# A change to a kernel

A Trainium2 kernel in raw Bass. Each change is traced through the code before it is run; then its result is given, and at the end why.

## The inputs

The reference program's inputs, by name, type and shape:

~~~text
x: float32 [16, 1024, 128]
adj: int32 [16, 1024, 1024]
L0_gnn_kernel_1: float32 [128, 256]
L0_gnn_bias_1: float32 [256]
L0_gnn_gamma_1: float32 [256]
L0_gnn_beta_1: float32 [256]
L0_gnn_kernel_2: float32 [256, 128]
L0_gnn_bias_2: float32 [128]
L0_gnn_gamma_2: float32 [128]
L0_gnn_beta_2: float32 [128]
L1_gnn_W: float32 [128, 128]
L1_gnn_a: float32 [256]
L2_gnn_a_0: float32 [128, 1]
L2_gnn_a_1: float32 [128, 1]
L2_gnn_a_2: float32 [128, 1]
L2_gnn_a_3: float32 [128, 1]
L3_gnn_W: float32 [128, 128]
L3_gnn_a: float32 [256, 1]
~~~

## The kernel

This version passes the check below. Parts that the changes do not touch are left out, as marked.

~~~python
import numpy as np
import concourse.bass as bass
from concourse import mybir
from contextlib import ExitStack
def gnn_stack_kernel(nc, x_in, adj, k1, b1, g1, be1, k2, b2, g2, be2,
                     w_l1, a_l1, a2_0, a2_1, a2_2, a2_3, w_l3, a_l3, out):
    fp32, i32 = mybir.dt.float32, mybir.dt.int32
    fp16, bf16, u8 = mybir.dt.float16, mybir.dt.bfloat16, mybir.dt.uint8
    fp8 = mybir.dt.float8e4
    EDGE, EDGE_VALUE, EDGES = 8, 2.0 ** -6, 0x08080808
    ALU = mybir.AluOpType
    ACT = mybir.ActivationFunctionType
    AXX = mybir.AxisListType.X
    P = 128
    B, N, D = x_in.shape
    T = N // P
    C0 = k1.shape[1]
    O2 = C0 // P
    HALF = 512
    CH = N // HALF
    NT = B * T
    LN_EPS, BN_EPS, SLOPE = 1e-5, 1e-3, 0.2
# ... lines 23 to 26 left out
    w_dram = nc.dram_tensor("w_scratch", (B, N, N), fp32).ap()
    y_dram = nc.dram_tensor("y_scratch", (B, T, P, O2, P), fp32).ap()
    pT_dram = nc.dram_tensor("pT_scratch", (B, P, N), fp32).ap()
    ctx = ExitStack()
    with ctx:
# ... lines 32 to 43 left out
        ident = sb("ident", [P, P])
# ... lines 45 to 60 left out
        ps = ctx.enter_context(nc.psum_tensor("ps", [P, 8, HALF], fp32))
# ... lines 62 to 71 left out
        loads1 = [(w1_sb[:, :], w_l1), (w3_sb[:, :], w_l3),
                  (a1_sb[:, :], a_l1.rearrange("(o p) -> p o", p=P)),
                  (a3_sb[:, :], a_l3.rearrange("(o p) k -> p (o k)", p=P))] \
            + [(a2_sb[:, k:k + 1], a) for k, a in enumerate((a2_0, a2_1, a2_2, a2_3))]
        loads0 = [(k1_sb[:, :], k1), (k2_sb[:, :, :], k2.rearrange("(o p) d -> p o d", p=P)),
                  (b1_sb[:, :], b1.rearrange("(o p) -> p o", p=P)), (g1_sb[:, :], g1.rearrange("(o p) -> p o", p=P)),
                  (be1_sb[:, :], be1.rearrange("(o p) -> p o", p=P)),
                  (b2_sb[:, :], b2.rearrange("(p o) -> p o", o=1)), (g2_sb[:, :], g2.rearrange("(p o) -> p o", o=1)),
                  (be2_sb[:, :], be2.rearrange("(p o) -> p o", o=1))]
# ... lines 81 to 86 stand in the diff
        X0W = 2 * P + 1
        GW = P + 1
        k1T = sb("k1T", [P, O2, P], stack=store_ctx)
# ... lines 90 to 92 left out
        whT_s = sb("whT_s", [P, HALF], stack=store_ctx)
        AB = 3
        with ExitStack() as a_ctx:
# ... lines 96 to 123 left out
            with nc.allow_non_contiguous_dma("small weight vectors"), nc.Block() as block:
# ... lines 125 to 136 left out
                def _(pool):
# ... lines 138 to 140 left out
                    for h in range(2):
                        cs = slice(h * HALF, (h + 1) * HALF)
                        for r in range(T):
                            pool.dma_start(adj_b[:, 0, r, cs], adj[0, r * P:r * P + P, cs]).then_inc(a_adj_in[0][r] if h else a_adj_half[r], 16)
                        if h == 0:
                            pool.memset(ident[:, :], 0.0).then_inc(ident_zero, 1)
                            pool.memset(mhalf[:, :], -0.5)
                            pool.wait_ge(ident_zero, 1)
                            pool.affine_select(out=ident[:, :], in_=ident[:, :], compare_op=ALU.not_equal, fill=1.0,
# ... lines 150 to 158 left out
                def _(dve):
# ... lines 160 to 170 left out
                    def shifts(b):
                        dve.wait_ge(a_rstd, b + 1)
                        nc.vector.scalar_tensor_tensor(sf_a[:, :], mv_a[:, :, 0], -1.0, rs_a[:, :], ALU.mult, ALU.mult)
                        dve.drain()
# ... lines 175 to 192 left out
                    def graph(b):
                        more = b + 1 < B
                        for c in range(T):
# ... lines 196 to 200 left out
                            if more and c == 3:
                                shifts(b + 1)
# ... lines 203 to 216 left out
                    nc.vector.tensor_copy(ident_bf[:, :], ident[:, :]).then_inc(a_ident_bf, 1)
# ... lines 218 to 220 left out
                    shifts(0)
# ... lines 222 to 228 left out
                def _(act):
# ... lines 230 to 232 left out
                    def keep_whT(b, h):
# ... lines 234 to 237 left out
                        nc.scalar.copy(whT_s[:, :], psWT[:, h * HALF:(h + 1) * HALF]).then_inc(a_whT_kept, 1)
                        act.wait_ge(a_whT_kept, n + 1)
                        act.dma_start(whT_dram[b, :, h * HALF:(h + 1) * HALF], whT_s[:, :]).then_inc(a_whT_out, 16)
                    for b in range(B):
                        for c in range(T):
                            n = b * T + c
                            act.wait_ge(a_turned, n + 1)
                            nc.scalar.activation(edges[:, b, c, :], psT[c % 2], ACT.Square, scale=EDGE_VALUE ** 0.5, saturate=False,
# ... lines 246 to 316 left out
        a_rep = sb("a_rep", [P, 4, P], side="right")
# ... lines 318 to 344 left out
        def first_norm_pe(pe):
            pe.wait_ge(m_eg, 1)
            nc.tensor.transpose(ps[0:1, 0, 0:P], eg[:, P:GW], ident[:, :]).then_inc(m_row_made, 1)
# ... lines 348 to 354 left out
            nc.tensor.transpose(ps[0:1, 7, 0:P], a2_sb[:, 0:1], ident[:, :]).then_inc(c_arow_made, 1)
# ... lines 356 to 370 left out
            nc.tensor.matmul(ps[:, 7, 2 * P:4 * P], w3T[:, :], a_rep[:, 2:4, :], start=True, stop=True).then_inc(v_made, 1)
# ... lines 372 to 456 left out
        with ExitStack() as b_ctx:
# ... lines 458 to 470 left out
            with nc.Block() as block:
                @block.sync
                def _(sp):
# ... lines 474 to 480 left out
                    def save(b, par):
                        sp.dma_start(maskT_dram[b], maskT[:, b, :, :]).then_inc(b_mask_out[par], 16)
                        sp.wait_ge(b_pT, b + 1)
                        sp.dma_start(pTf_dram[bass.ds(b, 1)].rearrange("a p n -> (a p) n"), pT_b[:, par, :]).then_inc(b_pT_out[par], 16)
                    for k in range(0, B // 2 - 1):
                        for par in range(2):
                            load(k * 2 + 2 + par, par)
                            save(k * 2 + par, par)
# ... lines 489 to 496 left out
                    for par in range(2):
                        save(B - 2 + par, par)
# ... lines 499 to 502 left out
                def _(dve):
                    def graph(b, par, fresh):
# ... lines 505 to 507 left out
                        nc.vector.tensor_tensor(row[:, :, :], psR.rearrange("p (t d) -> p t d", t=T),
                                                c_rep[:, :].unsqueeze(1).to_broadcast([P, T, P]), ALU.add)
# ... lines 510 to 512 left out
                        nc.vector.tensor_tensor(row[:, :, :], row[:, :, :],
                                                rdg_b[:, :].unsqueeze(2).to_broadcast([P, T, P]), ALU.mult)
# ... lines 515 to 521 left out
                    def stats(b, par):
                        dve.wait_ge(b_pT, b + 1)
                        for c in range(CH):
                            last = nc.vector.bn_stats(stats_2[:, bass.ds(b * CH + c, 1), :].rearrange("p a s -> p (a s)"),
                                                      pT_b[:, par, c * HALF:(c + 1) * HALF])
# ... lines 527 to 553 left out
                def _(act):
# ... lines 555 to 559 left out
                    def people(b, par, k, fresh):
# ... lines 561 to 564 left out
                        nc.scalar.activation(pT_b[:, par, :], psP[par], ACT.Identity, bias=b2_sb[:, 0:1],
                                             scale=1.0 / (RSCALE * EDGE_VALUE)).then_inc(b_pT, 1)
# ... lines 567 to 579 left out
                def _(pe):
                    def rows(b, par, k, fresh):
                        pe.wait_ge(b_whT_in[par], (k + 1) * 16)
                        if not fresh:
                            pe.wait_ge(b_row, b)
                        for t in range(T):
                            last = nc.tensor.matmul(psR[:, t * P:t * P + P], whT_b[:, par, t * P:t * P + P], k12[:, :],
                                                    start=True, stop=True)
                        last.then_inc(b_row_made, 1)
                    def product(b, par, fresh):
# ... lines 590 to 592 left out
                        for c in range(CH):
                            for t in range(T):
                                for part in (row_hi, row_lo):
                                    last = nc.tensor.matmul(psP[par][:, c * HALF:(c + 1) * HALF], part[:, par, t, :],
                                                            edges[:, b, t, c * HALF:(c + 1) * HALF],
# ... lines 598 to 601 left out
                    rows(0, 0, 0, True)
                    later_weights_pe(pe)
                    rows(1, 1, 0, False)
                    product(0, 0, True)
                    rows(2, 0, 1, False)
                    product(1, 1, True)
                    rows(3, 1, 1, False)
                    for k in range(1, B // 2 - 1):
                        for par in range(2):
                            product(k * 2 + par, par, False)
                            rows(k * 2 + 2 + par, par, k + 1, False)
# ... lines 613 to 617 left out
        with ExitStack() as c_ctx:
            def sbc(name, shape, dt=fp32):
                return sb(name, shape, dt, c_ctx)
            def csem(name):
                return stage_sem(name)
# ... lines 623 to 628 stand in the diff
            xB = [sbc(f"xB{k}", [P, T, P]) for k in range(2)]
            xC = [sbc(f"xC{k}", [P, T, P]) for k in range(3)]
            hN, hT = sbc("hN", [P, T, P]), sbc("hT_c", [P, N])
            hP = {x: sbc(f"hP_{x}", [P, T, PW]) for x in cases}
# ... lines 633 to 639 left out
            cols = {x: sbc(f"cols_{x}", [P, T, 2]) for x in cases}
            peak = {x: sbc(f"peak_{x}", [P, 1]) for x in cases}
            te, us = {x: sbc(f"te_{x}", [P, T]) for x in cases}, {x: sbc(f"us_{x}", [P, T]) for x in cases}
            least = {x: sbc(f"least_{x}", [P, T]) for x in cases}
            rec = {x: sbc(f"rec_{x}", [P, T]) for x in "ABC"}
# ... lines 645 to 651 stand in the diff
                S["A", n] = csem(f"A_{n}")
            S["A", "q_in"], S["A", "x_in"], S["B", "ring"] = q_in, x_in, off_in
            S["C", "quo_exp"] = csem("C_quo_exp")
            for n in ("var", "rstd", "shift", "h", "hT_made", "ahi", "lo", "gram", "kept", "lrelu", "exps", "turned", "low", "up", "tile", "rec", "quo", "done"):
                S["B", n] = csem(f"B_{n}")
            S["C", "out"] = [csem(f"C_out{k}") for k in range(3)]
# ... lines 658 to 668 left out
            LAST = {"A": ps[:, 7, :], "C": ps[:, 3, :]}
            TOPS = {x: LAST[x][:, 0:P] for x in cases}
# ... lines 671 to 673 left out
            TURNED = [(1, 0), (0, 0), (1, 0), (0, 0), (0, HALF), (1, 0), (1, HALF)]
# ... lines 675 to 677 left out
            with nc.Block() as block:
                @block.sync
                def _(sp):
                    def load_mask(x, b, p):
                        if b * PAIRS + p >= 2:
                            sp.wait_ge(S[x, "wts"], (b * PAIRS + p - 1) * 2)
                        sp.dma_start(ring[x][:, 2 * (p % 2):2 * (p % 2) + 2, :], maskT_dram[b, :, 2 * p:2 * p + 2, :]) \
                            .then_inc(S[x, "ring"][p % 2], 16)
                    def load_off(b, h):
                        if b > 0:
# ... lines 688 to 693 stand in the diff
                        sp.dma_start(qT[:, :], pTf_dram[b]).then_inc(S["A", "q_in"], 16)
                    def load_x(b):
                        if b > 1:
                            sp.wait_ge(S["A", "done"], (b - 1) * 2)
                        sp.dma_start(xA[b % 2][:, :, :], x_v[b]).then_inc(S["A", "x_in"][b % 2], 16)
                    def save(b):
                        sp.wait_ge(S["C", "done"], b + 1)
                        sp.dma_start(out_v[b], xC[b % 3][:, :, :]).then_inc(S["C", "out"][b % 3], 16)
                    for i in range(-1, B + 2):
# ... lines 703 to 708 stand in the diff
                            load_mask("C", i - 2, 2)
                            load_mask("C", i - 2, 3)
                        if 0 < i < B:
                            load_off(i, 0)
# ... lines 713 to 726 stand in the diff
                @block.gpsimd
                def _(pool):
# ... lines 729 to 731 left out
                    def upper(b, k):
# ... lines 733 to 738 left out
                        w = wts["B"][:, k, k * P:N]
                        pool.tensor_tensor(w, w, off_fp8[:, k, k * P:N], ALU.mult).then_inc(S["B", "up"], 1)
# ... lines 741 to 754 left out
                def _(dve):
# ... lines 756 to 764 left out
                    def shifts(x, b):
                        dve.wait_ge(S[x, "rstd"], b + 1)
                        nc.vector.scalar_tensor_tensor(sf_c[x][:, :], mv_c[x][:, :, 0], -1.0, rs_c[x][:, :], ALU.mult,
                                                       ALU.mult).then_inc(S[x, "shift"], 1)
                    def columns(x, b):
                        dve.wait_ge(S[x, "wh_made"], b + 1)
# ... lines 771 to 775 left out
                    def exponents(x, b):
# ... lines 777 to 779 left out
                        nc.vector.tensor_scalar(us[x][:, :], cols[x][:, :, 1], top[:, 0:1], US_MAX, ALU.add, ALU.min).then_inc(S[x, "us"], 1)
                        nc.vector.tensor_scalar(te[x][:, :], cols[x][:, :, 0], top[:, 0:1], None, ALU.subtract).then_inc(S[x, "te"], 1)
                    def lowest(x):
                        nc.vector.tensor_tensor(rec_top[:, 3, :], rec_top[:, 3, :], least[x][:, :], ALU.max)
                    def factors(x, b):
                        dve.wait_ge(S[x, "exp"], b + 1)
                        for banks, places, tiles in GROUPS:
                            a, t = banks.stop - banks.start, places.stop
                            e = hP[x][:, tiles, P:PW].rearrange("p (a t) d -> p a t d", a=a)
                            last = nc.vector.tensor_tensor(hP[x][:, tiles, 0:P].rearrange("p (a t) d -> p a t d", a=a),
                                                           VALUES[x][:, banks, places, 0:P], e.to_broadcast([P, a, t, P]), ALU.mult)
                        last.then_inc(S[x, "prod"], 1)
                        lowest(x)
                    def weights(x, b, j):
                        if j % 2 == 0:
# ... lines 795 to 801 stand in the diff
                        dve.wait_ge(S["B", "kept"], b * T + j + 1)
                        w = wts["B"][:, j, j * P:N]
                        nc.vector.scalar_tensor_tensor(w, w, SLOPE, w, ALU.mult, ALU.max).then_inc(S["B", "lrelu"], 1)
                    def lower(b, k):
# ... lines 806 to 810 left out
                        nc.vector.tensor_tensor(wts["B"][:, k + 1:T, ks], turned(k).rearrange("p (t q) -> p t q", q=P),
                                                off_fp8[:, k + 1:T, ks], ALU.mult).then_inc(S["B", "low"], 1)
                    def shares(x, b, m):
                        dve.wait_ge(S[x, "tile"], b * T + 2 * m + 2)
                        r = rec[x][:, 2 * m:2 * m + 2]
                        nc.vector.tensor_scalar(r.unsqueeze(2), Q_SLOTS[m % 2][:, :, P:PW], TINY, None, ALU.max)
                        dve.drain()
                        nc.vector.reciprocal(r, r).then_inc(S[x, "rec"], 1)
                    def add(x, b, h, new, old):
                        ts = slice(h * T // 2, (h + 1) * T // 2)
                        dve.wait_ge(S[x, "quo"], b * PARTS + (h + 1) * PARTS // 2)
                        nc.vector.tensor_tensor(new[:, ts, :], new[:, ts, :], old[:, ts, :], ALU.add).then_inc(S[x, "done"], 1)
                    def highest_share(x, k):
                        dve.drain()
                        nc.vector.tensor_tensor(rec_top[:, k, :], rec_top[:, k, :], rec[x][:, :], ALU.max)
# ... lines 826 to 831 left out
                    def run(i):
                        AA, GW, CA, nextA, post = 0 <= i < B, 1 <= i <= B, 2 <= i <= B + 1, i + 1 < B, 3 <= i <= B + 2
                        old = xC[(i - 3) % 3] if post else None
# ... lines 835 to 837 left out
                        def elu_positive():
                            dve.wait_ge(S["C", "quo"], (i - 2) * PARTS)
                            nc.vector.scalar_tensor_tensor(old[:, :, :], quo[:, :, :], 0.0, old[:, :, :], ALU.max, ALU.add)
                        def elu_negative():
                            dve.drain()
                            dve.wait_ge(S["C", "quo_exp"], i - 2)
                            nc.vector.scalar_tensor_tensor(old[:, :, :], elu[:, :, :], 1.0, old[:, :, :], ALU.min,
                                                           ALU.add).then_inc(S["C", "done"], 1)
# ... lines 846 to 851 stand in the diff
                        if post:
                            highest_share("C", 2)
                        if post and not GW:
                            elu_positive()
                        if GW:
                            leaky(i - 1, 1)
                        if CA:
# ... lines 859 to 862 left out
                        if CA:
                            factors("C", i - 2)
                        if GW:
                            leaky(i - 1, 3)
                            leaky(i - 1, 4)
# ... lines 868 to 876 stand in the diff
                            lower(i - 1, 1)
                            weights("C", i - 2, 2)
                            lower(i - 1, 2)
                            weights("C", i - 2, 3)
                            lower(i - 1, 3)
                            lower(i - 1, 4)
                            elu_negative()
                            weights("C", i - 2, 4)
                            lower(i - 1, 5)
                            lower(i - 1, 6)
                            for j in range(5, T):
                                weights("C", i - 2, j)
                            shares("C", i - 2, 0)
                            shares("C", i - 2, 1)
                            shares("B", i - 1, 0)
                            shares("B", i - 1, 1)
# ... lines 893 to 895 left out
                            shares("B", i - 1, 2)
                            shares("B", i - 1, 3)
# ... lines 898 to 902 left out
                            shares("C", i - 2, 2)
                            shifts("C", i - 1)
                            return
                        if nextA:
# ... lines 907 to 912 left out
                        if nextA:
                            dve.drain()
                            stats("A", newA, 0)
                        if AA:
                            shares("A", i, 0)
                        if GW:
                            lower(i - 1, 1)
                        if nextA:
                            stats("A", newA, 1)
                            moments("A")
                        if AA:
                            shares("A", i, 1)
                        if GW:
                            lower(i - 1, 2)
                        if CA:
                            weights("C", i - 2, 0)
# ... lines 929 to 931 left out
                        if AA:
                            shares("A", i, 2)
                            add("A", i, 0, newB, oldB)
                        if nextA:
                            shifts("A", i + 1)
                        if GW:
# ... lines 938 to 944 stand in the diff
                        if AA:
                            shares("A", i, 3)
                        if CA:
                            weights("C", i - 2, 3)
                        if AA:
# ... lines 950 to 953 left out
                        if GW:
                            shares("B", i - 1, 0)
                        if AA:
                            stats("B", newB, 1)
                            moments("B")
                        if CA:
                            weights("C", i - 2, 4)
                        if AA:
                            shifts("B", i)
                        if nextA:
                            columns("A", i + 1)
                        if CA:
                            weights("C", i - 2, 5)
                        if GW:
                            shares("B", i - 1, 1)
                        if nextA:
# ... lines 970 to 972 left out
                        if CA:
                            weights("C", i - 2, 6)
                        if GW:
# ... lines 976 to 991 stand in the diff
                            dve.drain()
                            stats("C", newC, 0)
                        if CA:
                            shares("C", i - 2, 0)
                        if GW:
# ... lines 997 to 1017 stand in the diff
                        run(i)
                @block.scalar
                def _(act):
                    def normed(x, b, src, h):
# ... lines 1022 to 1024 left out
                            act.wait_ge(S["B", "tile"], (b - 1) * T)
                        for t in range(h * T // 2, (h + 1) * T // 2):
                            if x == "B":
                                last = nc.scalar.activation(hV[b % 2][:, t, 0:P], src[:, t, :], ACT.Relu, bias=sf_c[x][:, t:t + 1],
                                                            scale=rs_c[x][:, t:t + 1])
                            else:
                                last = nc.scalar.activation(hN[:, t, :], src[:, t, :], ACT.Identity, bias=sf_c[x][:, t:t + 1],
                                                            scale=rs_c[x][:, t:t + 1])
                        if h == 1:
                            last.then_inc(S[x, "h"], 1)
                    def relu_hT(x, b, other, used):
                        act.wait_ge(S[x, "hT_made"], b + 1)
                        if used > 0:
                            act.wait_ge(S[other, "wh_made"], used)
                        nc.scalar.activation(hT[:, :], TURNS[x], ACT.Relu).then_inc(S[x, "hT"], 1)
                    def exps(x, b):
                        act.wait_ge(S[x, "te"], b + 1)
                        if b > 0:
                            act.wait_ge(S[x, "tile"], b * T)
# ... lines 1044 to 1055 stand in the diff
                        for t in range(h * T // 2, (h + 1) * T // 2):
                            last = nc.scalar.mul(hP[x][:, t, 0:P], VALUES[x][:, t // 3, t % 3, 0:P], hP[x][:, t, P:PW])
                        if h == 1:
                            last.then_inc(S[x, "prod"], 1)
                    def keep_scores(b, j):
                        act.wait_ge(S["B", "gram"], b * T + j + 1)
                        if j == 0 and b > 0:
                            act.wait_ge(S["B", "tile"], b * T)
                        nc.scalar.copy(wts["B"][:, j, j * P:N], P_SLOTS[j % 2][:, j * P:N]).then_inc(S["B", "kept"], 1)
                    def score_exps(b, j):
                        act.wait_ge(S["B", "lrelu"], b * T + j + 1)
                        w = wts["B"][:, j, j * P:N]
                        nc.scalar.activation(w, w, ACT.Exp, bias=shiftB[:, 0:1]).then_inc(S["B", "exps"], 1)
                    def scaled(x, b, m):
                        act.wait_ge(S[x, "rec"], b * PARTS + m + 1)
                        if m == 0 and x == "A" and b > 1:
                            act.wait_ge(S["B", "done"], (b - 1) * 2)
                        if m == 0 and x == "B" and b > 2:
                            act.wait_ge(S["C", "out"][b % 3], b // 3 * 16)
                        if m == 0 and x == "C" and b > 0:
                            act.wait_ge(S["C", "done"], b)
                        new = {"A": xB[b % 2], "B": xC[b % 3], "C": quo}[x]
                        for c in (2 * m, 2 * m + 1):
                            last = nc.scalar.mul(new[:, c, :], Q_SLOTS[m % 2][:, c % 2, 0:P], rec[x][:, c:c + 1])
                        last.then_inc(S[x, "quo"], 1)
                    def quotient_exps(b):
                        act.wait_ge(S["C", "quo"], (b + 1) * PARTS)
                        nc.scalar.activation(elu[:, :, :], quo[:, :, :], ACT.Exp).then_inc(S["C", "quo_exp"], 1)
                    def scale_q(b):
                        act.wait_ge(S["A", "q_in"], (b + 1) * 16)
                        nc.scalar.activation(qT[:, :], qT[:, :], ACT.Identity, bias=sh_2[:, 0:1], scale=sc_2[:, 0:1]) \
                            .then_inc(S["A", "q"], 1)
                    def run(i):
                        AA, GW, CA, nextA, post = 0 <= i < B, 1 <= i <= B, 2 <= i <= B + 1, i + 1 < B, 3 <= i <= B + 2
                        newA, newB, newC = xA[(i + 1) % 2], xB[i % 2], xC[(i - 1) % 3]
                        if post:
                            scaled("C", i - 3, 3)
                        if CA:
# ... lines 1094 to 1099 left out
                        if CA:
                            exps("C", i - 2)
                        if GW:
# ... lines 1103 to 1117 stand in the diff
                        if post:
                            quotient_exps(i - 3)
                        if i == B:
# ... lines 1121 to 1128 left out
                        if AA:
# ... lines 1130 to 1132 left out
                        if nextA:
                            normed("A", i + 1, newA, 0)
                            normed("A", i + 1, newA, 1)
                        if AA:
# ... lines 1137 to 1139 left out
                        if nextA:
# ... lines 1141 to 1143 left out
                        if AA:
                            normed("B", i, newB, 0)
                        if GW:
                            scaled("B", i - 1, 1)
                        if nextA:
                            exps("A", i + 1)
# ... lines 1150 to 1157 stand in the diff
                            factors("A", i + 1, 0)
                        if GW:
                            scaled("B", i - 1, 3)
                        if nextA:
                            factors("A", i + 1, 1)
                        if CA:
                            scaled("C", i - 2, 0)
                        if AA:
# ... lines 1166 to 1168 left out
                        if CA:
# ... lines 1170 to 1172 left out
                        if CA:
# ... lines 1174 to 1180 left out
                def _(pe):
                    free_p, free_q = [None, None], [None, None]
                    def take(free, slot, used, count):
                        if free[slot]:
                            pe.wait_ge(*free[slot])
                        free[slot] = (used, count)
                    def turn_q(b):
                        take(free_p, 0, S["A", "x1"], b + 1)
                        pe.wait_ge(S["A", "q"], b + 1)
                        for t in range(T):
                            last = nc.tensor.transpose(TURN_Q[:, t * P:t * P + P], qT[:, t * P:t * P + P], ident[:, :])
                        last.then_inc(S["A", "qT_made"], 1)
                    def turn_h(x, b, src, free, slot, used):
                        take(free, slot, S[x, used], b + 1)
                        pe.wait_ge(S[x, "h"], b + 1)
# ... lines 1196 to 1209 stand in the diff
                        nc.tensor.transpose(TOPS[x], peak[x][:, 0:1].to_broadcast([P, P]), ident[:, :]).then_inc(S[x, "top_made"], 1)
                    def values(x, b, free, t0, t1):
                        if t0 == 0:
                            take(free, 0, S[x, "prod"], b + 1)
                            take(free, 1, S[x, "peak"], b + 1)
                            pe.wait_ge(S[x, "hT"], b + 1)
                        for t in range(t0, t1):
                            last = nc.tensor.matmul(VALUES[x][:, t // 3, t % 3, :], hT[:, t * P:t * P + P], w_use[:, cases.index(x), :],
                                                    start=True, stop=True)
                        if t1 == T:
                            last.then_inc(S[x, "wh_made"], 1)
                    def gram(b, j):
                        take(free_p, j % 2, S["B", "kept"], b * T + j + 1)
                        if j == 0:
                            pe.wait_ge(S["B", "lo"], b + 1)
                        for c in range(j * P // HALF, CH):
                            cs = slice(max(c * HALF, j * P), (c + 1) * HALF)
# ... lines 1227 to 1231 left out
                    def turn_rows(b, k0, k1):
                        take(free_p, TURNED[k0][0], S["B", "low"], b * LT + k1)
                        for k in range(k0, k1):
                            pe.wait_ge(S["B", "exps"], b * T + k + 1)
                            for t in range(k + 1, T):
                                last = nc.tensor.transpose(turned(k)[:, (t - k - 1) * P:(t - k) * P], wts["B"][:, k, t * P:t * P + P],
                                                           ident[:, :])
                            last.then_inc(S["B", "turned"], 1)
                    def weigh(x, b, c):
                        if c % 2 == 0:
                            take(free_q, c // 2 % 2, S[x, "quo"], b * PARTS + c // 2 + 1)
                        if c == 0 and x != "B":
                            pe.wait_ge(S[x, "prod"], b + 1)
                        src = hV[b % 2] if x == "B" else hP[x]
                        for j in range(T):
# ... lines 1247 to 1249 left out
                            elif c == 0:
                                pe.wait_ge(S[x, "wts"], b * T + j + 1)
                            last = nc.tensor.matmul(Q_SLOTS[c // 2 % 2][:, c % 2, 0:PW], wts[x][:, j, c * P:c * P + P], src[:, j, :],
                                                    start=(j == 0), stop=(j == T - 1))
                        last.then_inc(S[x, "tile"], 1)
                    def run(i):
                        AA, GW, CA, nextA = 0 <= i < B, 1 <= i <= B, 2 <= i <= B + 1, i + 1 < B
                        if CA:
                            turn_h("C", i - 2, hN, free_q, 0, "hT")
                        for j in range(T):
                            if GW:
                                gram(i - 1, j)
                            if CA:
                                if j == 1:
                                    values("C", i - 2, free_q, 0, T)
# ... lines 1265 to 1273 stand in the diff
                            for c in range(T // 2):
                                weigh("C", i - 2, c)
# ... lines 1276 to 1280 left out
                        for c in range(T):
                            if AA:
# ... lines 1283 to 1290 stand in the diff
                            if GW:
                                weigh("B", i - 1, c)
                            if nextA:
                                if c == 1:
                                    turn_h("A", i + 1, hN, free_p, 1, "hT")
                                if c == 2:
# ... lines 1297 to 1304 stand in the diff
                            if c == 2 and AA:
                                turn_h("B", i, hV[i % 2], free_p, 0, "lo")
# ... lines 1307 to 1386 left out
        with nc.allow_non_contiguous_dma("column blocks of adj"), nc.Block() as block:
# ... lines 1388 to 1448 left out
            def _(act):
                with act.If(act.value_load(redo[0:1, 0:1]) != 0):
                    with act.Fori(0, B) as b:
                        with act.Fori(0, T) as t:
                            n = b * T + t
                            act.wait_ge(logits_ready, n + 1)
                            nc.scalar.activation(pro[:, :], sco[:, :], ACT.Exp, bias=nmax[:, 0:1],
# ... lines 1456 to 1462 left out
            def _(pe):
                with pe.If(pe.value_load(redo[0:1, 0:1]) != 0):
                    with pe.Fori(0, B) as b:
                        with pe.Fori(0, T) as t:
                            n = b * T + t
                            pe.wait_ge(adj_real, n + 1)
                            for r in range(T):
                                last = nc.tensor.transpose(pair(0)[:, r * P:r * P + P], tmp[:, r * P:r * P + P], ident[:, :])
# ... lines 1471 to 1574 left out
        with nc.Block() as block:
# ... lines 1576 to 1696 left out
            def _(act):
                with act.If(act.value_load(redo[0:1, 0:1]) != 0):
                    with act.Fori(0, B) as b:
                        for layer in range(LAYERS):
# ... lines 1701 to 1711 left out
                            with act.Fori(0, T) as t:
# ... lines 1713 to 1728 left out
                                if layer == 2:
                                    act.wait_ge(neg_ready, b * T + t + 1)
                                    nc.scalar.activation(exp_o[:, :], neg_o[:, :], ACT.Exp).then_inc(elu_exp, 1)
# ... lines 1732 to 1793 left out
~~~

## The check

Each version is built for the chip and then run in the instruction-level simulator with its race detector on. The run must end, and the outputs must be finite and agree with the reference within bounds. A version can fail by a data race, a semaphore race, a deadlock, NaN or inf, wrong values, a read of memory that it has not written, or a refusal by the build. The simulator fills memory that was never written with NaN and refuses most reads of bytes that still belong to an earlier tile. The race detector takes semaphore waits and drains, with what follows from them, as order. Queue order serves between TensorE's matmuls and transposes, except in the row-tile case below; on another engine it does not order a compute instruction's write after an earlier compute instruction's read, whatever the distance. It also counts as data races, when nothing orders them, two engines on one PSUM bank and 32-partition quadrant, reads included; two matmuls from different row tiles of one tiling mode into one bank and quadrant; and two Pool instructions in which different Q7 cores both read or both write the same 16 partitions, the cores being counted from each operand's start partition. A wait on an engine's compute instruction covers its earlier compute instructions. Most reads of SBUF or PSUM bytes last written under another tensor's name are refused, padding included.

## Change 1, to the kernel above

~~~diff
--- before.py
+++ after.py
@@ -81,6 +81,7 @@
         whT_dram = nc.dram_tensor("whT_scratch", (B, P, N), fp32).ap()
         maskT_dram = nc.dram_tensor("maskT_scratch", (B, P, T, N), u8).ap()
         pTf_dram = nc.dram_tensor("pTf_scratch", (B, P, N), fp32).ap()
+        row_dram = {x: nc.dram_tensor(f"row_scratch_{x}", (2, T, P), fp32).ap() for x in "AC"}
         NT = B * T
         RSCALE = 1024.0
         ROW_MAX = 6e4
@@ -623,6 +624,7 @@
             cases = ("A", "C")
             wts = {x: sbc(f"wts_{x}", [P, T, N]) for x in "ABC"}
             row_e = {x: sbc(f"row_{x}", [P, N]) for x in cases}
+            row_s = {x: a_rep[0:T, k, :] for k, x in enumerate(cases)}
             ring = {"A": ring_A, "C": sbc("ring_C", [P, MR, N], u8)}
             off_fp8 = off[:, :, :].bitcast(fp8)
             elu, quo = sbc("elu", [P, T, P]), sbc("quo", [P, T, P])
@@ -645,7 +647,7 @@
             S = {}
             for x in cases:
                 for n in ("var", "rstd", "shift", "h", "hT_made", "hT", "s_made", "s_row", "peak", "top_made", "top",
-                          "us", "te", "exp", "wh_made", "prod", "wts", "tile", "rec", "quo", "done"):
+                          "us", "te", "exp", "s_kept", "s_out", "wh_made", "prod", "wts", "tile", "rec", "quo", "done"):
                     S[x, n] = csem(f"{x}_{n}")
             S["A", "ring"], S["C", "ring"] = ring_A_in, [csem(f"C_ring{k}") for k in range(2)]
             for n in ("q", "qT_made", "x1"):
@@ -688,6 +690,12 @@
                             sp.wait_ge(S["B", "up"], b * T)
                             sp.wait_ge(S["B", "low"], b * LT)
                         sp.dma_start(off[:, 4 * h:4 * h + 4, :], maskT_dram[b, :, 4 * h:4 * h + 4, :]).then_inc(S["B", "ring"][h], 16)
+                    def load_row(x, b):
+                        sp.wait_ge(S[x, "s_out"], (b + 1) * 16)
+                        if b > 0:
+                            sp.wait_ge(S[x, "wts"], b * T)
+                        sp.dma_start(row_e[x][:, :], row_dram[x][b % 2].rearrange("t p -> (t p)").partition_broadcast(P)) \
+                            .then_inc(S[x, "s_row"], 16)
                     def load_q(b):
                         if b > 0:
                             sp.wait_ge(S["A", "qT_made"], b)
@@ -703,6 +711,8 @@
                         if 1 <= i + 1 < B:
                             load_mask("A", i + 1, 0)
                             load_mask("A", i + 1, 1)
+                        if 0 <= i - 2 < B:
+                            load_row("C", i - 2)
                         if 1 <= i + 2 < B:
                             load_q(i + 2)
                         if 0 <= i - 2 < B:
@@ -713,14 +723,16 @@
                             load_off(i, 1)
                         if 2 <= i + 2 < B:
                             load_x(i + 2)
-                        if 0 <= i - 3:
-                            save(i - 3)
+                        if 0 <= i + 1 < B:
+                            load_row("A", i + 1)
                         if 0 <= i - 1 < B:
                             load_mask("C", i - 1, 0)
                             load_mask("C", i - 1, 1)
                         if 0 <= i + 1 < B:
                             load_mask("A", i + 1, 2)
                             load_mask("A", i + 1, 3)
+                        if 0 <= i - 3:
+                            save(i - 3)
                     save(B - 1)
                     for k in range(3):
                         sp.wait_ge(S["C", "out"][k], len(range(k, B, 3)) * 16)
@@ -795,7 +807,7 @@
                             dve.wait_ge(S[x, "ring"][j // 2 % 2], (b * (PAIRS // 2) + j // 4 + 1) * 16)
                         if j == 0:
                             dve.wait_ge(S[x, "exp"], b + 1)
-                            dve.wait_ge(S[x, "s_row"], 2 * b + 2)
+                            dve.wait_ge(S[x, "s_row"], (b + 1) * 16)
                         nc.vector.scalar_tensor_tensor(wts[x][:, j, :], row_e[x][:, :], least[x][:, j:j + 1], ring[x][:, j % MR, :],
                                                        ALU.max, ALU.mult).then_inc(S[x, "wts"], 1)
                     def leaky(b, j):
@@ -846,6 +858,7 @@
                         if post:
                             shares("C", i - 3, 3)
                         if AA:
+                            weights("A", i, 6)
                             weights("A", i, 7)
                         if GW:
                             leaky(i - 1, 0)
@@ -868,9 +881,8 @@
                             leaky(i - 1, 5)
                             leaky(i - 1, 6)
                             leaky(i - 1, 7)
-                        if post and GW:
+                        if i == B:
                             elu_positive()
-                        if i == B:
                             lower(i - 1, 0)
                             weights("C", i - 2, 0)
                             weights("C", i - 2, 1)
@@ -938,7 +950,7 @@
                             lower(i - 1, 5)
                             lower(i - 1, 6)
                         if post and GW:
-                            elu_negative()
+                            elu_positive()
                         if CA:
                             weights("C", i - 2, 1)
                             weights("C", i - 2, 2)
@@ -976,16 +988,14 @@
                             shares("B", i - 1, 2)
                         if CA:
                             weights("C", i - 2, 7)
+                        if GW:
+                            shares("B", i - 1, 3)
+                        if post and GW:
+                            elu_negative()
                         if nextA:
-                            weights("A", i + 1, 0)
                             lowest("A")
-                            weights("A", i + 1, 1)
-                        if GW:
-                            shares("B", i - 1, 3)
                         if post and not GW:
                             elu_negative()
-                        if nextA:
-                            weights("A", i + 1, 2)
                         if GW:
                             highest_share("B", 1)
                             add("B", i - 1, 1, newC, oldC)
@@ -997,21 +1007,24 @@
                             stats("C", newC, 1)
                             moments("C")
                         if nextA:
-                            weights("A", i + 1, 3)
+                            weights("A", i + 1, 0)
+                        if GW:
+                            shifts("C", i - 1)
+                        if nextA:
+                            weights("A", i + 1, 1)
                         if CA:
                             shares("C", i - 2, 1)
-                        if GW:
-                            shifts("C", i - 1)
                         if AA:
                             split_g(i)
                             split_ag(i)
                         if nextA:
-                            weights("A", i + 1, 4)
+                            weights("A", i + 1, 2)
+                            weights("A", i + 1, 3)
                         if CA:
                             shares("C", i - 2, 2)
                         if nextA:
+                            weights("A", i + 1, 4)
                             weights("A", i + 1, 5)
-                            weights("A", i + 1, 6)
                     for k in range(2):
                         nc.vector.memset(hV[k][:, :, P:PW], 1.0)
                     for i in range(-1, B + 3):
@@ -1044,12 +1057,15 @@
                             act.wait_ge(S[x, "wts"], b * T)
                         nc.scalar.activation(hP[x][:, :, P:PW], te[x][:, :].unsqueeze(2), ACT.Exp)
                         nc.scalar.activation(least[x][:, :], te[x][:, :], ACT.Exp, scale=SLOPE - 1.0).then_inc(S[x, "exp"], 1)
-                    def row_power(x, b, h):
-                        act.wait_ge(S[x, "s_made"], 2 * b + h + 1)
-                        if h == 0 and b > 0:
-                            act.wait_ge(S[x, "wts"], b * T)
-                        nc.scalar.activation(row_e[x][:, h * HALF:(h + 1) * HALF], LAST[x], ACT.Exp, scale=1.0 - SLOPE) \
-                            .then_inc(S[x, "s_row"], 1)
+                    def row_power(x, b):
+                        act.wait_ge(S[x, "s_made"], b + 1)
+                        if b > 0:
+                            act.wait_ge(S[x, "s_out"], b * 16)
+                        nc.scalar.activation(row_s[x][:, :], LAST[x][0:T, 0:P], ACT.Exp, scale=1.0 - SLOPE).then_inc(S[x, "s_kept"], 1)
+                        act.wait_ge(S[x, "s_kept"], b + 1)
+                        if b > 1:
+                            act.wait_ge(S[x, "s_row"], (b - 1) * 16)
+                        act.dma_start(row_dram[x][b % 2], row_s[x][:, :]).then_inc(S[x, "s_out"], 16)
                     def factors(x, b, h):
                         if h == 0:
                             act.wait_ge(S[x, "exp"], b + 1)
@@ -1103,15 +1119,13 @@
                             keep_scores(i - 1, 3)
                             keep_scores(i - 1, 4)
                         if CA:
-                            row_power("C", i - 2, 0)
+                            row_power("C", i - 2)
                         if GW:
                             keep_scores(i - 1, 5)
                             keep_scores(i - 1, 6)
                             keep_scores(i - 1, 7)
                             for j in range(1, 4):
                                 score_exps(i - 1, j)
-                        if CA:
-                            row_power("C", i - 2, 1)
                         if GW:
                             for j in range(4, T):
                                 score_exps(i - 1, j)
@@ -1150,8 +1164,7 @@
                         if AA:
                             normed("B", i, newB, 1)
                         if nextA:
-                            row_power("A", i + 1, 0)
-                            row_power("A", i + 1, 1)
+                            row_power("A", i + 1)
                         if GW:
                             scaled("B", i - 1, 2)
                         if nextA:
@@ -1196,14 +1209,10 @@
                         for t in range(T):
                             last = nc.tensor.transpose(TURNS[x][:, t * P:t * P + P], src[:, t, 0:P], ident[:, :])
                         last.then_inc(S[x, "hT_made"], 1)
-                    def rows(x, b, free, h):
-                        take(free, 1, S[x, "s_row"], 2 * b + h + 1)
-                        if h == 0:
-                            pe.wait_ge(S[x, "us"], b + 1)
-                        for t in range(T // 2):
-                            last = nc.tensor.transpose(LAST[x][:, t * P:t * P + P],
-                                                       us[x][:, h * T // 2 + t:h * T // 2 + t + 1].to_broadcast([P, P]), ident[:, :])
-                        last.then_inc(S[x, "s_made"], 1)
+                    def rows(x, b, free):
+                        take(free, 1, S[x, "s_kept"], b + 1)
+                        pe.wait_ge(S[x, "us"], b + 1)
+                        nc.tensor.transpose(LAST[x][0:T, 0:P], us[x][:, :], ident[:, :]).then_inc(S[x, "s_made"], 1)
                     def highest(x, b, free, slot):
                         take(free, slot, S[x, "top"], b + 1)
                         pe.wait_ge(S[x, "peak"], b + 1)
@@ -1265,9 +1274,7 @@
                                 if j == 2:
                                     highest("C", i - 2, free_q, 1)
                                 if j == 4:
-                                    rows("C", i - 2, free_q, 0)
-                        if CA and not AA:
-                            rows("C", i - 2, free_q, 1)
+                                    rows("C", i - 2, free_q)
                         if i == B:
                             for k0, k1 in GROUPS_T:
                                 turn_rows(i - 1, k0, k1)
@@ -1283,8 +1290,6 @@
                                 weigh("A", i, c)
                             if c == 0 and nextA:
                                 turn_q(i + 1)
-                            if c == 0 and CA and AA:
-                                rows("C", i - 2, free_q, 1)
                             if GW and c < len(GROUPS_T):
                                 turn_rows(i - 1, *GROUPS_T[c])
                         for c in range(T):
@@ -1297,8 +1302,8 @@
                                     values("A", i + 1, free_p, 0, T)
                                 if c == 3:
                                     highest("A", i + 1, free_p, 1)
-                                if c in (4, 5):
-                                    rows("A", i + 1, free_p, c - 4)
+                                if c == 4:
+                                    rows("A", i + 1, free_p)
                         for c in range(T):
                             if CA:
                                 weigh("C", i - 2, c)
~~~

### Trace

1. The hunks in order.
 - `row_dram`: a DRAM scratch of two slots [T, P] per case.
 - `row_s`: views `a_rep[0:T, k, :]`, k=0 for A and 1 for C.
 - Semaphores `s_kept` and `s_out` for A and C.
 - SP: `load_row` broadcasts a DRAM row into `row_e`; calls for C and A are added, and `save` moves to the end of the iteration.
 - DVE `weights`: the `s_row` target becomes (b+1)*16.
 - DVE `run`: A tile 6 moves to the next run; `elu_positive` and `elu_negative` move; A tiles 0 to 4 move later; `shares("B", i-1, 3)` moves earlier; `lowest("A")` now precedes `weights("A", i + 1, 0)`.
 - ACT: `row_power` becomes one exp on [T, P] plus a DMA.
 - PE: `rows` becomes one transpose of `us` into `LAST[x][0:T, 0:P]`; its second calls go.

2. Shapes and legality. `us[x]` is [128, 8] fp32, so its transpose is [8, 128] in bank 7 (A) or 3 (C), partitions 0 to 7. ACT reads that PSUM and writes SBUF partitions 0 to 7, both legal. `row_dram` is (t, p); flattened, element t*128+p matches the old column order. The DMA touches only SBUF and DRAM. Each operand is legal.

3. Is `a_rep` still wanted elsewhere? Its printed reader is the `w3T` matmul on `a_rep[:, 2:4, :]`. The new views take rows 0 and 1, in a later Block than `later_weights_pe`. ACT writes `row_s` before its own DMA reads it, behind `act.wait_ge(S[x, "s_kept"], b + 1)`. That pair is ordered.

4. Reuse of `row_s` and `row_dram`. At b=0 no extra wait is needed. At b=1 ACT waits `s_out` ≥ 16, so DMA 0 has read `row_s`. At b=2 it also waits `s_row` ≥ 16, so the load from DRAM slot 0 has landed before slot 0 is rewritten. At b=B-1 the target is (B-2)*16, the load of b-2. The Trainium skill's DMA page says a full multiple of 16 is what shows that data landed. Each `s_out` and `s_row` DMA is issued only after the previous one completed (`load_row(b)` waits `wts` ≥ 8b, which follows `s_row` of b-1). No two are in flight on one semaphore.

5. `row_e` reuse: `load_row` waits `wts` ≥ b*8, so all eight `weights` of the previous graph have read it. The wait formerly in `row_power` is carried over.

6. PSUM. `rows` calls `take(free, 1, S[x, "s_kept"], b + 1)`; the slot's last holder was `highest`, freed by `top`. Later users of slot 1 wait `s_kept`, which rises when the ACT read has finished. For C, `weigh("A", i, 0)` takes slot 0 on `prod` first. This holds.

7. Can SP deadlock? At iteration i, `load_mask("A", i+1, 0)` waits 8(i+1)-2, the tiles 0 to 5 that end `run(i-1)`; pair 1 waits 8(i+1), tiles 6 and 7 now at the head of DVE `run(i)`. Tile 6 needs ring pair 3, loaded in iteration i-1 after A tiles 0 to 3. `load_row("C", i-2)` waits for ACT, which waits for PE at j=4; neither needs a later SP item of that iteration. `load_row("A", i+1)` follows `load_x(i+2)`, whose target (i+1)*2 is met by `add("A", i, ...)`. `save(i-3)` last waits on `elu_negative`, before the A tiles. `scaled("B", i-1, 0)` needs only `save(i-4)`, from iteration i-1. No cycle shows.

8. ELU moves. For i < B with GW, positive now precedes negative within the run. For i=B both stand in the branch that returns. For i > B the `not GW` pair serves. ACT overwrites `quo` only after `C done` ≥ b, and its `rec` also comes from a later DVE step. The order holds.

9. `lowest("A")`. The body is `nc.vector.tensor_tensor(rec_top[:, 3, :], rec_top[:, 3, :], least[x][:, :], ALU.max)`, with no wait. `least["A"]` is written by ACT in `exps`, whose activation ends `.then_inc(S[x, "exp"], 1)`. Before the change `weights("A", i + 1, 0)` ran first and held `dve.wait_ge(S[x, "exp"], b + 1)` under `j == 0`. Now `lowest` comes first. Does another wait cover it?

10. First trip, i=-1: AA, GW, CA and post are all false. DVE runs the printed A steps: stats, moments, `shifts("A", 0)`, `columns("A", 0)` (waits `wh_made` from PE), then exponents, whose last op increments `te`. ACT `exps` waits `te` ≥ 1 and only then writes `least`. The next printed DVE step is `lowest("A")`, and the `exp` ≥ 1 wait comes after it, in `weights`. Nothing printed orders the read behind the write; the call that lines 970 to 972 hold is left out.

11. A middle trip, i=2. Could `shares("B", 1, 3)` cover it through PE? It waits `tile` ≥ 16. PE `weigh("B", 1, 6)` waits on slot 1's `quo` for m=1, from `scaled("B", 1, 1)`, which ACT issues before `exps("A", 3)`; `rows("A", 3, ...)` waits `us`, a DVE event. `elu_negative`, which runs only from i=3 on, waits `quo_exp`, which ACT's run raises ahead of `exps("A", i + 1)`. `weights("C", 0, 6)` concerns ring and C events, and `weights("C", 0, 7)` takes no wait. None is past `exps("A", 3)`, so the gap stays. C is unaffected: its `factors` waits `exp` before `lowest`.

12. Timing at i=-1: DVE can issue `lowest` right after `te`, while ACT must first do the `hP` exp. The read may then see bytes not yet written, a secondary face of the same fault. The last trip, i=B-1 being absorbed by nextA false, has no such call; every earlier run has it.

13. Weighing: the DMA row path, slots and queues close. The unordered ACT write and DVE read of `least["A"]` exist on every schedule, from the first run. The forecast is a data race; a read of unwritten bytes at i=-1 is the nearest alternative.

Verdict before the run: it fails with a data race (chance of passing: 6 in 100).

### Result

The version read memory that it had not written, or went out of bounds.

~~~text
RuntimeError: Attempt to read data for sbuf tensor least_A (id: 131) accessed memory that's potentially conflicting with
  - adj_b (line 33, 
~~~

## Trying a fix

Steps 9, 10 and 12 found it: `least_A` in the message is the tile that `lowest("A")` reads before ACT's `exps` writes it, so its bytes still carry `adj_b`. The message is cut after "line 33,". A wait for `exp` ≥ i+2 keeps the new order.

~~~diff
--- before.py
+++ after.py
@@ -994,4 +994,5 @@
                             elu_negative()
                         if nextA:
+                            dve.wait_ge(S["A", "exp"], i + 2)
                             lowest("A")
                         if post and not GW:
~~~

For graph i+1 the target is i+2, the count that `weights` takes at `j == 0`, so the read follows ACT's write on each trip. ACT reaches `exps("A", i + 1)` after `scaled("B", i - 1, 1)` and the first half of B's norm, whose DVE inputs stand earlier, so no cycle is added. The DMA row path, the reused `a_rep` rows and the moved calls were not run past this point; a fault hidden there is the main risk. Chance of passing: 85 in 100.

The patched version passed the check.

The run confirms that an `exp` wait ahead of `lowest("A")` is enough for the check; the patched version was not run on a chip. It cures the fault and keeps every moved call. The wait stands before `add("B", i - 1, 1, newC, oldC)`, which already waits for the `quo` count of `scaled("B", i - 1, 3)`, and ACT issues that after `exps("A", i + 1)`. C needs no mending, since `factors` waits first.

## Why change 1 failed

The deciding rule is the check's: most reads of SBUF or PSUM bytes last written under another tensor's name are refused, and VectorE's read of `least_A` is one. At i = -1 that refusal came before any race report. Before the change `lowest("A")` stood behind the wait for `exp` that `weights("A", i + 1, 0)` takes at `j == 0`.

A chip would be exposed too: the overview page of the Trainium skill says engines synchronise only through semaphores, so the maximum could take in another tensor's bytes or old values. What follows from a wrong `rec_top` is in lines left out; not run.

The trace in hindsight. Step 9 found the cause and step 12 named the very symptom, that the read "may then see bytes not yet written", yet called it "a secondary face of the same fault". Step 13 then ranked a data race first without asking which report comes first at i = -1. The printed code pointed to it: `exps` issues an activation into `hP[x][:, :, P:PW]` before the one that writes `least`, and under AA, GW and CA false no printed work for DVE lies in between. The first `lowest` therefore likely reads too early, and the check states that most reads of bytes last written under another tensor's name are refused.

Step 12 also words i = B-1 as the last trip: it is the first with `nextA` false, and DVE runs on to i = B+2. That every earlier run, from -1 to B-2, has the call is true. The patched version keeps the whole row path and the moved ELU calls, and it passed, so the trace's closing of those parts stands.

To carry over. When a call with no wait of its own is moved ahead of the call whose wait covered it, check the first trip: if the buffer has never been written under its name, the read may be refused before any race is reported.
